# A change to a kernel

A Trainium2 kernel in raw Bass. Each change is traced through the code before it is run; then its result is given, and at the end why.

## The inputs

From the reference program:

~~~python
kernel_name = 'mk_adj_resnorm_d1_adj_r2_208f80'
_drawn_inputs = setup_inputs
def setup_inputs(seed: int=0):
    np.random.seed(seed)
    _w = jnp.asarray
    def _rec_inputs():
        import jax
        import jax.numpy as jnp
        _gk = jax.random.key(seed)
        x = 0.0001732 + 1 * jax.random.normal(jax.random.fold_in(_gk, 1), (5120, 64), jnp.float32)
        _a = jax.random.bernoulli(jax.random.fold_in(_gk, 2), 0.00078125, (5120, 5120))
        _af = _a.astype(jnp.float32)
        _af = _af * jax.random.uniform(jax.random.fold_in(_gk, 3), (5120, 5120), jnp.float32, 0.05, 0.02)
        adj = _af
        return (x, adj)
    x, adj = _rec_inputs()
    def _L0_gnn_setup():
        import jax, jax.numpy as jnp
        import numpy as np
        N_USERS = 2048
        N_ITEMS = 3072
        EMB = 64
        LN_EPS = 1e-05
        key = jax.random.key(seed)
        ks = jax.random.split(key, 10)
        N = N_USERS + N_ITEMS
        ego = jax.random.normal(ks[0], (N, EMB), jnp.float32)
        adj = (jax.random.uniform(ks[1], (N, N), jnp.float32) < 0.01).astype(jnp.float32) * 0.02
        xav = float(np.sqrt(6.0 / (EMB + EMB)))
        W_u = jax.random.uniform(ks[2], (EMB, EMB), jnp.float32, -xav, xav)
        W_i = jax.random.uniform(ks[3], (EMB, EMB), jnp.float32, -xav, xav)
        diag_u = jax.random.uniform(ks[4], (N_USERS,), jnp.float32, 0.99, 1.01)
        diag_i = jax.random.uniform(ks[5], (N_ITEMS,), jnp.float32, 0.99, 1.01)
        par_u = jax.random.uniform(ks[6], (2,), jnp.float32, 0.0, 0.99)
        par_i = jax.random.uniform(ks[7], (2,), jnp.float32, 0.0, 0.99)
        ln_gamma = jnp.ones((EMB,), jnp.float32)
        ln_beta = jnp.zeros((EMB,), jnp.float32)
        return {'ego_embeddings': ego, 'adj': adj, 'W_u': W_u, 'diag_u': diag_u, 'par_u': par_u, 'W_i': W_i, 'diag_i': diag_i, 'par_i': par_i, 'ln_gamma': ln_gamma, 'ln_beta': ln_beta}
    _L0_gnn_all = _L0_gnn_setup()
    _L0_gnn_in = {k: v for k, v in _L0_gnn_all.items() if k in ('W_u', 'diag_u', 'par_u', 'W_i', 'diag_i', 'par_i', 'ln_gamma', 'ln_beta')}
    del _L0_gnn_all
    return {'x': x, 'adj': adj, 'L0_gnn_W_u': _L0_gnn_in['W_u'], 'L0_gnn_diag_u': _L0_gnn_in['diag_u'], 'L0_gnn_par_u': _L0_gnn_in['par_u'], 'L0_gnn_W_i': _L0_gnn_in['W_i'], 'L0_gnn_diag_i': _L0_gnn_in['diag_i'], 'L0_gnn_par_i': _L0_gnn_in['par_i'], 'L0_gnn_ln_gamma': _L0_gnn_in['ln_gamma'], 'L0_gnn_ln_beta': _L0_gnn_in['ln_beta']}
def setup_inputs(seed=0):
    import zlib
    import numpy as np
    out = dict(_drawn_inputs(seed))
    spreads = {'L0_gnn_ln_gamma': (1.0, 0.2), 'L0_gnn_ln_beta': (0.0, 0.1)}
    factors = {'L0_gnn_diag_u': 8.0, 'L0_gnn_W_i': 6.328, 'L0_gnn_diag_i': 8.0}
    for name, (base, spread) in spreads.items():
        noise = np.random.default_rng([zlib.crc32(name.encode()), seed]).standard_normal(out[name].shape)
        drawn = base * np.exp(spread * noise) if base else spread * noise
        out[name] = jnp.asarray(drawn.astype(out[name].dtype))
    for name, factor in factors.items():
        out[name] = (out[name] * factor).astype(out[name].dtype)
    return out
~~~

## The kernel

This version passes the check below.

~~~python
from contextlib import ExitStack
import concourse.bass as bass
from concourse import mybir
F32 = mybir.dt.float32
BF16 = mybir.dt.bfloat16
ALU = mybir.AluOpType
ACT = mybir.ActivationFunctionType
AX_X = mybir.AxisListType.X
P = 128
S = 32
R = P // S
V = 4
QUAD = P * V
BLOCK = 512
M = BLOCK // P
EPS = 1e-5
MOVES = {
    "vector": [(0, 0), (1, 1), (2, 2), (3, 3), (0, 1), (2, 3)],
    "scalar": [(1, 0), (3, 2), (0, 2), (1, 3), (2, 0), (3, 1)],
    "dma": [(0, 3), (1, 2), (2, 1), (3, 0)],
}
def build(nc, x, adj, W_u, diag_u, par_u, W_i, diag_i, par_i, gamma, beta, out):
    N, D = x.shape
    NU = diag_u.shape[0]
    QUADS = N // QUAD
    PAIRS = QUADS // 2
    LAST = PAIRS - 1
    VQ = 2 * LAST
    BLOCKS = N // BLOCK
    UQ = NU // QUAD
    UP = UQ // 2
    G = 2 * V
    assert N % (2 * QUAD) == 0 and N % BLOCK == 0 and NU % (2 * QUAD) == 0 and 2 * D == P
    x_rows = x.rearrange("(q p v) f -> p q v f", p=P, v=V)
    out_rows = out.rearrange("(q p v) f -> p q v f", p=P, v=V)
    adj_rows = adj.rearrange("(q p v) c -> q p v c", p=P, v=V)
    with ExitStack() as ctx:
        def sb(name, shape, dt=F32):
            return ctx.enter_context(nc.sbuf_tensor(name, shape, dt))
        def sem(name):
            return ctx.enter_context(nc.semaphore(name))
        raw = sb("raw", [P, QUADS, V, BLOCK])
        adjT = sb("adjT", [P, QUADS, R, QUAD])
        squares = sb("squares", [P, 2, R, QUAD])
        x_sb = sb("x_sb", [P, QUADS, V, D])
        e_sb = sb("e_sb", [P, QUADS, V, D])
        tT_sb = sb("tT_sb", [P, BLOCK])
        t_sb = sb("t_sb", [P, M, D])
        ident = sb("ident", [P, P])
        centre = sb("centre", [P, 2, D])
        w2 = sb("w2", [P, 2, P])
        zeros = sb("zeros", [P, 512], BF16)
        scale = sb("scale", [P, QUADS, V])
        par = sb("par", [P, 2, 2])
        par01 = sb("par01", [P, 2])
        gb = sb("gb", [P, 2, D])
        eps = sb("eps", [P, 1])
        stat = sb("stat", [P, PAIRS, 7, G])
        xT = adjT[:, 2 * LAST:QUADS, :, :].rearrange("p q i n -> p (q i) n")[:, 0:PAIRS, :]
        yT = e_sb[:, :, :, :].rearrange("p (b q) v f -> p b (q v f)", q=2)
        hT = raw[:, 0:2, :, :].rearrange("p q v c -> p (q v) c")[:, 0:PAIRS, :]
        h_ps = ctx.enter_context(nc.psum_tensor("h_ps", [P, PAIRS, 512], F32))
        t_ps = ctx.enter_context(nc.psum_tensor("t_ps", [P, BLOCK], F32))
        tr_ps = ctx.enter_context(nc.psum_tensor("tr_ps", [P, 2, 512], F32))
        raw_loaded = [sem(f"raw_loaded{q}") for q in range(QUADS)]
        x_loaded = sem("x_loaded")
        w_loaded = sem("w_loaded")
        scale_loaded = sem("scale_loaded")
        gb_loaded = sem("gb_loaded")
        w2_zeroed = sem("w2_zeroed")
        ident_zeroed = sem("ident_zeroed")
        ident_ready = sem("ident_ready")
        centre_set = sem("centre_set")
        centre_ready = sem("centre_ready")
        constants_ready = sem("constants_ready")
        xT_done = sem("xT_done")
        xT_copied = sem("xT_copied")
        yT_done = sem("yT_done")
        yT_copied = sem("yT_copied")
        y_done = sem("y_done")
        y_scaled = sem("y_scaled")
        par_ready = sem("par_ready")
        scale_ready = sem("scale_ready")
        e_ready = sem("e_ready")
        x2_ready = sem("x2_ready")
        quad_gathered = sem("quad_gathered")
        pair_spread = sem("pair_spread")
        quad_squared = sem("quad_squared")
        vector_moved = sem("vector_moved")
        scalar_moved = sem("scalar_moved")
        dma_moved = [sem(f"dma_moved{k}") for k in range(2)]
        tile_turned = sem("tile_turned")
        tile_stored = sem("tile_stored")
        gather_done = sem("gather_done")
        gather_copied = sem("gather_copied")
        t_turned = sem("t_turned")
        t_ready = sem("t_ready")
        hT_copied = sem("hT_copied")
        h_centred = sem("h_centred")
        squared1 = sem("squared1")
        summed1 = sem("summed1")
        rooted1 = sem("rooted1")
        inverted1 = sem("inverted1")
        scaled1 = sem("scaled1")
        times_gamma = sem("times_gamma")
        affine_done = sem("affine_done")
        summed2 = sem("summed2")
        centred2 = sem("centred2")
        squared2 = sem("squared2")
        varied2 = sem("varied2")
        rooted2 = sem("rooted2")
        inverted2 = sem("inverted2")
        out_ready = sem("out_ready")
        out_stored = sem("out_stored")
        block = ctx.enter_context(nc.Block())
        def wait(eng, s, n):
            if not isinstance(n, int) or n > 0:
                eng.wait_ge(s, n)
        def couple(b, c):
            return 2 * b + c // 2, 2 * (c % 2)
        def part(q, k, i, to):
            return squares[S * i:S * i + S, k, to, :], adjT[S * to:S * to + S, q, i, :]
        @block.sync
        def _(sp):
            def load(j, q):
                if q < VQ:
                    wait(sp, quad_squared, (j - 1) * VQ + q + 1)
                else:
                    wait(sp, tile_turned, (j - 1) * G + V * (q - VQ + 1))
                sp.dma_start(raw[:, q, :, :], adj_rows[q, :, :, bass.ds(j * BLOCK, BLOCK)])\
                    .then_inc(raw_loaded[q], 16)
            def move(j, q):
                for i, to in MOVES["dma"]:
                    src, dst = part(q, q % 2, i, to)
                    sp.dma_start(dst, src).then_inc(dma_moved[q % 2], 16)
            sp.dma_start(x_sb[:, :, :, :], x_rows).then_inc(x_loaded, 16)
            sp.wait_ge(w2_zeroed, 1)
            for k, w in enumerate((W_u, W_i)):
                for a in range(2):
                    sp.dma_start(w2[D * a:D * a + D, k, D * a:D * a + D], w).then_inc(w_loaded, 16)
            for q in range(QUADS):
                load(0, q)
            def whole_block(j):
                for q in range(QUADS):
                    load(j + 1, q)
                    if q < VQ:
                        move(j, q)
            whole_block(0)
            with sp.Fori(1, BLOCKS - 1) as j:
                whole_block(j)
            for q in range(VQ):
                sp.wait_ge(quad_squared, (BLOCKS - 1) * VQ + q + 1)
                move(BLOCKS - 1, q)
            for b in range(PAIRS):
                sp.wait_ge(out_ready, b + 1)
                sp.dma_start(out_rows[:, 2 * b:2 * b + 2, :, :], e_sb[:, 2 * b:2 * b + 2, :, :])\
                    .then_inc(out_stored, 16)
            sp.wait_ge(out_stored, 16 * PAIRS)
        @block.gpsimd
        def _(pool):
            nc.gpsimd.memset(ident[:, :], 0.0).then_inc(ident_zeroed, 1)
            nc.gpsimd.memset(w2[:, :, :], 0.0).then_inc(w2_zeroed, 1)
            pool.wait_ge(ident_zeroed, 1)
            nc.gpsimd.affine_select(out=ident[:, :], in_=ident[:, :], compare_op=ALU.not_equal, fill=1.0,
                                    base=0, pattern=[[-1, P]], channel_multiplier=1).then_inc(ident_ready, 1)
            for b in range(PAIRS):
                pool.wait_ge(y_scaled, b + 1)
                s = e_sb[:, 2 * b:2 * b + 2, :, :]
                nc.gpsimd.tensor_tensor(s, s, x_sb[:, 2 * b:2 * b + 2, :, :], ALU.add).then_inc(e_ready, 1)
            for k, g in enumerate((gamma, beta)):
                pool.dma_start(gb[:, k, :], g.partition_broadcast(P)).then_inc(gb_loaded, 16)
            pool.wait_ge(e_ready, PAIRS)
            x2 = x_sb[:, :, :, :].rearrange("p q v f -> p (q v) f")
            nc.gpsimd.tensor_tensor(x2, x2, x2, ALU.add).then_inc(x2_ready, 1)
            pool.wait_ge(gb_loaded, 16 * 2)
            pool.wait_ge(x2_ready, 1)
            nc.gpsimd.tensor_tensor(x2, x2, gb[:, 1:2, :].to_broadcast([P, QUADS * V, D]), ALU.add)\
                .then_inc(x2_ready, 1)
            nc.gpsimd.memset(centre[:, :, :], 0.0).then_inc(centre_set, 1)
            pool.wait_ge(centre_set, 1)
            for a in range(2):
                nc.gpsimd.memset(centre[D * a:D * a + D, a, :], -1.0 / D).then_inc(centre_set, 1)
            pool.wait_ge(centre_set, 3)
            cc = centre[:, :, :].rearrange("p a f -> p (a f)")
            nc.gpsimd.tensor_tensor(cc, cc, ident[:, :], ALU.add).then_inc(centre_ready, 1)
            for b in range(PAIRS):
                pool.wait_ge(scaled1, b + 1)
                if b == 0:
                    pool.wait_ge(x2_ready, 2)
                z = e_sb[:, 2 * b:2 * b + 2, :, :].rearrange("p q v f -> p (q v) f")
                nc.gpsimd.tensor_tensor(z, z, gb[:, 0:1, :].to_broadcast([P, G, D]), ALU.mult).then_inc(times_gamma, 1)
                pool.wait_ge(times_gamma, b + 1)
                nc.gpsimd.tensor_tensor(z, z, x2[:, G * b:G * b + G, :], ALU.add).then_inc(affine_done, 1)
        @block.scalar
        def _(act):
            for k, p in enumerate((par_u, par_i)):
                act.dma_start(par[:, k, :], p.partition_broadcast(P)).then_inc(scale_loaded, 16)
            for a, b, d in ((0, UQ, diag_u), (UQ, QUADS, diag_i)):
                act.dma_start(scale[:, a:b, :], d.rearrange("(q p v) -> p q v", p=P, v=V)).then_inc(scale_loaded, 16)
            for b in range(PAIRS):
                act.wait_ge(xT_done, b + 1)
                nc.scalar.copy(xT[:, b, :], h_ps[:, b, :]).then_inc(xT_copied, 1)
            for b in range(PAIRS):
                act.wait_ge(yT_done, b + 1)
                nc.scalar.copy(yT[:, b, :], h_ps[:, b, :]).then_inc(yT_copied, 1)
            def move(j, q):
                act.wait_ge(quad_squared, j * VQ + q + 1)
                for i, to in MOVES["scalar"]:
                    src, dst = part(q, q % 2, i, to)
                    last = nc.scalar.copy(dst, src)
                last.then_inc(scalar_moved, 1)
            def store(j, u):
                act.wait_ge(tile_turned, j * G + u + 1)
                nc.scalar.copy(adjT[:, VQ + u // V, :, P * (u % V):P * (u % V) + P],
                               tr_ps[:, u % 2, :].rearrange("p (m r) -> p m r", r=P)).then_inc(tile_stored, 1)
            for q in range(VQ):
                move(0, q)
            with act.Fori(1, BLOCKS) as j:
                for u in range(G):
                    store(j - 1, u)
                for q in range(VQ):
                    move(j, q)
            for u in range(G):
                store(BLOCKS - 1, u)
            act.wait_ge(constants_ready, 2)
            def rows(b):
                return e_sb[:, 2 * b:2 * b + 2, :, :].rearrange("p q v f -> p (q v f)")
            def root(b, of, to):
                return nc.scalar.activation(stat[:, b, to, :], stat[:, b, of, :], ACT.Sqrt,
                                            bias=eps[:, :], scale=1.0 / D)
            for n in range(PAIRS + 2):
                if n < PAIRS:
                    act.wait_ge(pair_spread, PAIRS * (BLOCKS - 1) + n + 1)
                    nc.scalar.copy(hT[:, n, :], h_ps[:, n, :]).then_inc(hT_copied, 1)
                    act.wait_ge(h_centred, n + 1)
                    nc.scalar.activation(rows(n), h_ps[:, n, :], ACT.Square).then_inc(squared1, 1)
                    act.wait_ge(summed1, n + 1)
                    root(n, 0, 1).then_inc(rooted1, 1)
                if 0 <= n - 1 < PAIRS:
                    act.wait_ge(centred2, n)
                    nc.scalar.activation(h_ps[:, n - 1, :], rows(n - 1), ACT.Square).then_inc(squared2, 1)
                if 0 <= n - 2:
                    act.wait_ge(varied2, n - 1)
                    root(n - 2, 4, 5).then_inc(rooted2, 1)
        @block.vector
        def _(dve):
            nc.vector.memset(zeros[:, :], 0.0).then_inc(constants_ready, 1)
            nc.vector.memset(eps[:, :], EPS).then_inc(constants_ready, 1)
            dve.wait_ge(scale_loaded, 16 * 4)
            nc.vector.tensor_tensor(par01[:, :], par[:, :, 0], par[:, :, 1], ALU.mult).then_inc(par_ready, 1)
            dve.wait_ge(par_ready, 1)
            for k, (a, b) in enumerate(((0, UQ), (UQ, QUADS))):
                nc.vector.tensor_scalar(scale[:, a:b, :], scale[:, a:b, :], par01[:, k:k + 1], None,
                                        ALU.mult).then_inc(scale_ready, 1)
            dve.wait_ge(scale_ready, 2)
            for b in range(PAIRS):
                dve.wait_ge(y_done, b + 1)
                s = scale[:, 2 * b:2 * b + 2, :].rearrange("p q v -> p (q v)").unsqueeze(2).to_broadcast([P, G, D])
                nc.vector.tensor_tensor(e_sb[:, 2 * b:2 * b + 2, :, :].rearrange("p q v f -> p (q v) f"),
                                        h_ps[:, b, :].rearrange("p (g f) -> p g f", f=D), s,
                                        ALU.mult).then_inc(y_scaled, 1)
            def square(j, q):
                k = q % 2
                dve.wait_ge(raw_loaded[q], 16 * (j + 1))
                if isinstance(j, int) and j == 0:
                    dve.wait_ge(quad_gathered, q + 1)
                elif k == 0:
                    dve.wait_ge(pair_spread, (j - 1) * PAIRS + q // 2 + 1)
                n = j * VQ + q - 1
                wait(dve, vector_moved, n)
                wait(dve, scalar_moved, n)
                wait(dve, dma_moved[k], 16 * len(MOVES["dma"]) * (j * (VQ // 2) + q // 2))
                nc.vector.transpose(squares[:, k, :, :].rearrange("p t (a r) -> p a t r", r=S),
                                    raw[:, q, :, :].rearrange("p v (m t c) -> p (v m) t c", t=R, c=S))\
                    .then_inc(quad_squared, 1)
            def move(j, q):
                dve.wait_ge(quad_squared, j * VQ + q + 1)
                for i, to in MOVES["vector"]:
                    src, dst = part(q, q % 2, i, to)
                    last = nc.vector.tensor_copy(dst, src)
                last.then_inc(vector_moved, 1)
            def finish_t(j):
                dve.wait_ge(gather_done, j + 1)
                nc.vector.tensor_copy(tT_sb[:, :], t_ps[:, :]).then_inc(gather_copied, 1)
                for half in range(2):
                    dve.wait_ge(t_turned, 2 * j + half + 1)
                    nc.vector.tensor_reduce(
                        t_sb[:, 2 * half:2 * half + 2, :],
                        tr_ps[:, half, 0:2 * P].rearrange("p (m s f) -> p m f s", m=2, s=2),
                        AX_X, ALU.add).then_inc(t_ready, 1)
            def whole_block(j):
                for q in range(VQ):
                    square(j, q)
                    move(j, q)
                finish_t(j)
            whole_block(0)
            with dve.Fori(1, BLOCKS) as j:
                whole_block(j)
            def over_row(b, k):
                return stat[:, b, k, :].unsqueeze(2).to_broadcast([P, G, D])
            def bank(b):
                return h_ps[:, b, :].rearrange("p (g f) -> p g f", f=D)
            def rows(b):
                return e_sb[:, 2 * b:2 * b + 2, :, :].rearrange("p q v f -> p (q v) f")
            def first_norm(b):
                dve.wait_ge(squared1, b + 1)
                nc.vector.tensor_reduce(stat[:, b, 0, :], rows(b), AX_X, ALU.add).then_inc(summed1, 1)
                dve.wait_ge(rooted1, b + 1)
                nc.vector.reciprocal(stat[:, b, 2, :], stat[:, b, 1, :]).then_inc(inverted1, 1)
                dve.wait_ge(inverted1, b + 1)
                nc.vector.tensor_tensor(rows(b), bank(b), over_row(b, 2), ALU.mult).then_inc(scaled1, 1)
            def second_mean(b):
                dve.wait_ge(affine_done, b + 1)
                nc.vector.tensor_reduce(stat[:, b, 3, :], rows(b), AX_X, ALU.add).then_inc(summed2, 1)
                dve.wait_ge(summed2, b + 1)
                nc.vector.scalar_tensor_tensor(rows(b), over_row(b, 3), -1.0 / D, rows(b), ALU.mult, ALU.add)\
                    .then_inc(centred2, 1)
            def second_norm(b):
                dve.wait_ge(squared2, b + 1)
                nc.vector.tensor_reduce(stat[:, b, 4, :], bank(b), AX_X, ALU.add).then_inc(varied2, 1)
                dve.wait_ge(rooted2, b + 1)
                nc.vector.reciprocal(stat[:, b, 6, :], stat[:, b, 5, :]).then_inc(inverted2, 1)
                dve.wait_ge(inverted2, b + 1)
                nc.vector.tensor_tensor(rows(b), rows(b), over_row(b, 6), ALU.mult).then_inc(out_ready, 1)
            for n in range(PAIRS + 2):
                if n < PAIRS:
                    first_norm(n)
                if 0 <= n - 1 < PAIRS:
                    second_mean(n - 1)
                if 0 <= n - 2:
                    second_norm(n - 2)
        @block.tensor
        def _(pe):
            pe.wait_ge(ident_ready, 1)
            pe.wait_ge(x_loaded, 16)
            for b in range(PAIRS):
                for c in range(4):
                    q, v = couple(b, c)
                    last = nc.tensor.transpose(h_ps[:, b, P * c:P * c + P],
                                               x_sb[:, q, v:v + 2, :].rearrange("p v f -> p (v f)"), ident[:, :])
                last.then_inc(xT_done, 1)
            pe.wait_ge(w_loaded, 16 * 4)
            for b in range(PAIRS):
                pe.wait_ge(xT_copied, b + 1)
                nc.tensor.matmul(h_ps[:, b, :], w2[:, 0 if b < UP else 1, :], xT[:, b, :],
                                 start=True, stop=True).then_inc(yT_done, 1)
            for b in range(PAIRS):
                pe.wait_ge(yT_copied, b + 1)
                for c in range(4):
                    last = nc.tensor.transpose(h_ps[:, b, P * c:P * c + P], yT[:, b, P * c:P * c + P], ident[:, :])
                last.then_inc(y_done, 1)
            def gather(j, b, c):
                q, v = couple(b, c)
                if c % 2 == 0:
                    pe.wait_ge(raw_loaded[q], 16 * (j + 1))
                for k in range(2):
                    last = nc.tensor.matmul(t_ps[D * k:D * k + D, :], e_sb[:, q, v + k, :], raw[:, q, v + k, :],
                                            start=(b == 0 and c == 0), stop=(b == LAST and c == 3))
                if b == LAST and c == 3:
                    last.then_inc(gather_done, 1)
                elif c % 2 == 1 and b < LAST and isinstance(j, int):
                    last.then_inc(quad_gathered, 1)
            def turn_tile(j, u):
                if u >= 2:
                    pe.wait_ge(tile_stored, j * G + u - 1)
                for m in range(M):
                    last = nc.tensor.transpose(tr_ps[:, u % 2, P * m:P * m + P],
                                               raw[:, VQ + u // V, u % V, P * m:P * m + P], ident[:, :])
                last.then_inc(tile_turned, 1)
            def turn_t(j, half):
                if half == 0:
                    pe.wait_ge(gather_copied, j + 1)
                pe.wait_ge(tile_stored, j * G + half + 1)
                for m in range(2):
                    last = nc.tensor.transpose(tr_ps[:, half, P * m:P * m + P],
                                               tT_sb[:, P * (2 * half + m):P * (2 * half + m + 1)], ident[:, :])
                last.then_inc(t_turned, 1)
            def spread(j, b, m):
                if m == 0 and b < LAST:
                    pe.wait_ge(vector_moved, j * VQ + 2 * b + 2)
                    pe.wait_ge(scalar_moved, j * VQ + 2 * b + 2)
                    for k in range(2):
                        pe.wait_ge(dma_moved[k], 16 * len(MOVES["dma"]) * (j * (VQ // 2) + b + 1))
                if m == 0 and b == LAST:
                    pe.wait_ge(tile_stored, (j + 1) * G)
                for k in range(2):
                    if b < LAST:
                        cols = adjT[:, 2 * b + k, :, :].rearrange("p i (v m r) -> p m v i r", v=V, m=M)[:, m, :, :, :]
                    else:
                        cols = adjT[:, 2 * b + k, m, :]
                    last = nc.tensor.matmul(h_ps[D * k:D * k + D, b, :], t_sb[:, m, :], cols,
                                            start=False, stop=(m == M - 1), skip_group_check=True)
                if m == M - 1:
                    last.then_inc(pair_spread, 1)
            def turn_over(j, more):
                def gather_more(c):
                    if more:
                        gather(j + 1, 0, c)
                turn_tile(j, 0)
                turn_tile(j, 1)
                turn_t(j, 0)
                turn_t(j, 1)
                gather_more(0)
                for half in range(2):
                    pe.wait_ge(t_ready, 2 * j + half + 1)
                    turn_tile(j, 2 + half)
                gather_more(1)
                turn_tile(j, 4)
                spread(j, 0, 0)
                turn_tile(j, 5)
                gather_more(2)
                spread(j, 0, 1)
                turn_tile(j, 6)
                gather_more(3)
                spread(j, 0, 2)
                turn_tile(j, 7)
                spread(j, 0, 3)
            for b in range(PAIRS):
                pe.wait_ge(e_ready, b + 1)
                for c in range(4):
                    gather(0, b, c)
            pe.wait_ge(constants_ready, 2)
            for b in range(PAIRS):
                nc.tensor.matmul(h_ps[:, b, :], zeros[:, 0:P], zeros[:, :], start=True, stop=True)
            with pe.Fori(1, BLOCKS) as j:
                turn_over(j - 1, True)
                for b in range(1, PAIRS):
                    for c in range(4):
                        gather(j, b, c)
                        spread(j - 1, b, c)
            def centre_h(b):
                if b == 0:
                    pe.wait_ge(centre_ready, 1)
                pe.wait_ge(hT_copied, b + 1)
                rows = h_ps[:, b, :].rearrange("p (s v f) -> p v s f", s=2, v=V)
                for v in range(V):
                    last = nc.tensor.matmul(rows[:, v, :, :], hT[:, b, P * v:P * v + P], centre[:, :, :],
                                            start=True, stop=True)
                last.then_inc(h_centred, 1)
            turn_over(BLOCKS - 1, False)
            for b in range(1, PAIRS):
                for m in range(M):
                    spread(BLOCKS - 1, b, m)
                centre_h(b - 1)
            centre_h(LAST)
_NAMES = ["x", "adj", "L0_gnn_W_u", "L0_gnn_diag_u", "L0_gnn_par_u", "L0_gnn_W_i", "L0_gnn_diag_i",
          "L0_gnn_par_i", "L0_gnn_ln_gamma", "L0_gnn_ln_beta"]
def kernel(**inputs):
    import numpy as np
    import concourse.bacc as bacc
    from concourse.bass_utils import run_bass_kernel_spmd
    nc = bacc.Bacc("TRN2", target_bir_lowering=False, num_devices=1)
    arrays, args = {}, []
    for name in _NAMES:
        a = np.ascontiguousarray(inputs[name])
        arrays[f"in_{name}"] = a
        args.append(nc.dram_tensor(f"in_{name}", a.shape, mybir.dt.from_np(a.dtype), kind="ExternalInput").ap())
    out = nc.dram_tensor("out_0", inputs["x"].shape, F32, kind="ExternalOutput").ap()
    build(nc, *args, out)
    r = run_bass_kernel_spmd(nc, [arrays], core_ids=[0])
    return r.results[0]["out_0"]
~~~

## The check

Each version is built for the chip and then run in the instruction-level simulator with its race detector on. The run must end, and the outputs must be finite and agree with the reference within bounds. A version can fail by a data race, a semaphore race, a deadlock, NaN or inf, wrong values, a read of memory that it has not written, or a refusal by the build. The simulator fills memory that was never written with NaN and refuses most reads of bytes that still belong to an earlier tile. The race detector takes semaphore waits and drains, with what follows from them, as order. Queue order serves between TensorE's matmuls and transposes, except in the row-tile case below; on another engine it does not order a compute instruction's write after an earlier compute instruction's read, whatever the distance. It also counts as data races, when nothing orders them, two engines on one PSUM bank and 32-partition quadrant, reads included; two matmuls from different row tiles of one tiling mode into one bank and quadrant; and two Pool instructions in which different Q7 cores both read or both write the same 16 partitions, the cores being counted from each operand's start partition. A wait on an engine's compute instruction covers its earlier compute instructions. Most reads of SBUF or PSUM bytes last written under another tensor's name are refused, padding included.

## Change 1, to the kernel above

~~~diff
--- before.py
+++ after.py
@@ -14,6 +14,7 @@
 BLOCK = 512
 M = BLOCK // P
 EPS = 1e-5
+T_AFTER = 5
 MOVES = {
     "vector": [(0, 0), (1, 1), (2, 2), (3, 3), (0, 1), (2, 3)],
     "scalar": [(1, 0), (3, 2), (0, 2), (1, 3), (2, 0), (3, 1)],
@@ -213,15 +214,19 @@
                 act.wait_ge(tile_turned, j * G + u + 1)
                 nc.scalar.copy(adjT[:, VQ + u // V, :, P * (u % V):P * (u % V) + P],
                                tr_ps[:, u % 2, :].rearrange("p (m r) -> p m r", r=P)).then_inc(tile_stored, 1)
-            for q in range(VQ):
+            for q in range(T_AFTER + 1):
                 move(0, q)
             with act.Fori(1, BLOCKS) as j:
                 for u in range(G):
                     store(j - 1, u)
-                for q in range(VQ):
+                for q in range(T_AFTER + 1, VQ):
+                    move(j - 1, q)
+                for q in range(T_AFTER + 1):
                     move(j, q)
             for u in range(G):
                 store(BLOCKS - 1, u)
+            for q in range(T_AFTER + 1, VQ):
+                move(BLOCKS - 1, q)
             act.wait_ge(constants_ready, 2)
             def rows(b):
                 return e_sb[:, 2 * b:2 * b + 2, :, :].rearrange("p q v f -> p (q v f)")
@@ -292,7 +297,8 @@
                 for q in range(VQ):
                     square(j, q)
                     move(j, q)
-                finish_t(j)
+                    if q == T_AFTER:
+                        finish_t(j)
             whole_block(0)
             with dve.Fori(1, BLOCKS) as j:
                 whole_block(j)
~~~

### Trace

1. Hunks, in order.
   - Module constant `T_AFTER = 5`.
   - ACT: `move(0, q)` now runs for q 0..5. In the loop, after the eight `store(j - 1, u)`, come `move(j - 1, 6..7)` and then `move(j, 0..5)`. After the last stores come `move(BLOCKS - 1, 6..7)`. Touched: `squares`, `adjT`, `tr_ps`, `quad_squared`, `scalar_moved`, `tile_stored`.
   - DVE: `finish_t(j)` runs after `move(j, 5)` instead of after `move(j, 7)`. Touched: `t_ps`, `tT_sb`, `tr_ps`, `t_sb`, `gather_copied`, `t_ready`.

2. Shapes: N=5120, QUADS=10, PAIRS=5, VQ=8, BLOCKS=10, G=8. ACT's order of moves is 0:0..5, 0:6..7, 1:0..5, and so on to 9:6..7. That is 80 increments in the old order, so `scalar_moved` = 8j+q+1 still means move (j,q).

3. Can DVE starve on squares 6 and 7, which ACT now serves late? `square(j,6)` waits `scalar_moved` for 8j+5 and `square(j,7)` for 8j+6. Moves 0..5 give exactly 8j+6 before any store of block j. With T_AFTER=5 the count fits with nothing to spare.

4. `square(j+1,0)` waits for 8j+7, that is ACT's `move(j,6)`, behind `store(j,7)`, which needs `tile_turned` 8j+8. On PE, `turn_tile(j,7)` is preceded by `t_ready` 2j+2, `spread(j,0,*)` and `gather(j+1,0,*)`. The t_ready increments now precede square 6; the spread needs only counts 8j+2 and DMA moves of quads 0 and 1; the gather needs raw quads 0 and 1 of block j+1, loaded after `quad_squared` 8j+1 and 8j+2. None of these depends on `move(j,6)`, so no cycle is found here.

5. Does `finish_t(j)` wait for something DVE has still to do? It needs `gather_done` j+1. For j=0, PE gathers all quads without a square. For j=5, PE interleaves `gather(5,b,c)` with `spread(4,b,c)`; b=3 wants vector and scalar counts 40. DVE's were made before block 5; ACT's move(4,7) follows stores of block 4 and needs only `quad_squared` 40. SP's loads of raw 8 and 9 for block 5 need `tile_turned` 36 and 40, from `turn_over(4)`.

6. `finish_t(j)` then waits `t_turned`. `turn_t(j,0)` wants `tile_stored` 8j+1, and ACT reaches `store(j,0)` after moves (j,0..5), whose `quad_squared` 8j+6 comes before finish_t. That closes for j=0, 5 and 9. For SP, load(j+1,6) waits on square(j,6), which follows finish_t, while raw 0 and 1 were issued earlier.

7. Could a square be overwritten while delayed ACT still reads it? Slot 0 holds (j,6); its next writer `square(j+1,0)` waits for 8j+7. Slot 1 holds (j,7); `square(j+1,1)` waits for 8j+8. Both are exact covers of the late moves. Vector counts are the same, and the DMA wait at (j+1,0) is 64*(4j+4), all four slot-0 quads of block j.

8. Is the `t_sb` write now too early for `spread(j-1,4,3)`, issued after `gather(j,4,3)`? `gather_done` alone would not cover it. The reduce waits `t_turned` 2j+1, raised by `turn_t(j,0)`, later on PE; a wait on an engine's compute instruction covers its earlier compute instructions. `tT_sb`'s old readers, turn_t(j-1), precede `gather_done`.

9. PSUM banks: the Trainium skill's PSUM page counts any two engines on one bank and quadrant as a collision. DVE reads `tr_ps[half]` after `turn_t`, which waited for `tile_stored` of that half; ACT's next read needs `turn_tile(j,2+half)`, behind `t_ready`. DVE's `t_ps` read ends before `gather_copied`, which PE awaits before `gather(j+1,0,0)`. ACT's moves touch SBUF only.

10. Did PE lean on `t_ready` meaning that all moves were over? `spread` for b<4 waits for its vector, scalar and DMA counts explicitly, up to 8j+8 at b=3. The write of `adjT` quad 6 by the late ACT move follows `square(j,6)`, which waited `pair_spread` 5(j-1)+4, so the old spread has read it.

11. Tail: the spread at (9,3,0) wants 80; ACT issues moves 9:6 and 9:7 before `constants_ready` and the norm loop. hT overlays raw 0 and 1; ACT has seen `quad_squared` 80 and then waits `pair_spread` 46, behind the last gathers on those quads. DVE's norms begin after move(9,7), and its new order leaves the sums the same.

12. Operands are unchanged; `j - 1` as a loop expression goes straight to `wait_ge`, and slices use static q. The riskiest new access is ACT's late read of `squares` slot 0 for (j,6), closed by `wait(dve, scalar_moved, n)` at 8j+7. The next is the `t_sb` write, closed by `t_turned`. No fault was found; a pass is forecast.

Verdict before the run: it passes the check (chance of passing: 95 in 100).

### Result

The version passed the check.

## Why change 1 passed

A near version deadlocked:

~~~text
DeadlockException: Deadlock detected!
simulate(): machine quiescent with 23 timeline(s) still parked — deadlock:
  core 0 I-105: parked on SemWait { wait: SyncWait { sync_type: semaphore, id: 132, ant_name: Some("quad_squared"), wait_mode: sem_ge_imm, wait_value: Some(7), wait_reg: None }, receive_overhead_ns: 0 }
  core 0 I-1125: parked on SemWait { wait: SyncWait { sync_type: semaphore, id: 138, ant_name: Some("tile_stored"), wait_mode: sem_ge_reg, wait_value: None, wait_reg: Some("PE_tmp_1122") }, receive_overhead_ns: 29 }
[cut]
~~~

From that version to this one:

~~~diff
--- before.py
+++ after.py
@@ -215,13 +215,17 @@
                 nc.scalar.copy(adjT[:, VQ + u // V, :, P * (u % V):P * (u % V) + P],
                                tr_ps[:, u % 2, :].rearrange("p (m r) -> p m r", r=P)).then_inc(tile_stored, 1)
-            for q in range(VQ):
+            for q in range(T_AFTER + 1):
                 move(0, q)
             with act.Fori(1, BLOCKS) as j:
                 for u in range(G):
                     store(j - 1, u)
-                for q in range(VQ):
+                for q in range(T_AFTER + 1, VQ):
+                    move(j - 1, q)
+                for q in range(T_AFTER + 1):
                     move(j, q)
             for u in range(G):
                 store(BLOCKS - 1, u)
+            for q in range(T_AFTER + 1, VQ):
+                move(BLOCKS - 1, q)
             act.wait_ge(constants_ready, 2)
             def rows(b):
~~~

The change could most easily have broken in the cycle between ACT and DVE. With `finish_t` after square 5, DVE waits for `t_turned`. PE's `turn_t(j, 0)` first waits for `tile_stored` at 8j+1, and that increment comes from ACT's `store(j, 0)`. ACT must therefore reach its stores without needing square 6. `for q in range(T_AFTER + 1): move(0, q)`, and the same range for `move(j, q)` in the loop, ensure this: the last wait before the stores is `quad_squared` 8j+6, which DVE posts before `finish_t(j)`.

The near version kept `for q in range(VQ)` on ACT. Its message shows a wait for `quad_squared` 7, which is 0·8+6+1: square 6 of block 0 was never made. ACT's `move(0, 6)` waits for that value, and so does SP's `load(1, 6)`; the printed line does not name the engine. The other printed wait is on `tile_stored` with a PE register, likely the one in `turn_t(0, 0)`. Square 6 stood behind `finish_t(0)`, which stood behind that turn, which stood behind ACT's store, which stood behind `move(0, 6)`.

The postponed moves stay safe. `square(j, 7)` needs `scalar_moved` 8j+6, exactly what moves 0..5 supply, and `square(j+1, 0)` waits for 8j+7 before it rewrites the slot that `move(j, 6)` reads. The deciding rule, that each engine's queue stops at an unmet wait, is visible in the code and the message.

The trace in hindsight. The forecast was right. Step 6 decided it: ACT reaches `store(j,0)` after moves 0..5, needing only `quad_squared` 8j+6. Step 3 supplied the other half, `scalar_moved` 8j+6 for square 7. Step 4 has one slip: it says `turn_tile(j,7)` is preceded by "`spread(j,0,*)`". Only m=0, 1 and 2 precede it; `spread(j, 0, 3)` follows. The semaphore waits for that pair stand at m=0, so the conclusion holds. The other counts recompute: 36 and 40 in step 5, 8j+7 and 8j+8 in step 7, 5(j-1)+4 in step 10, 80 and 46 in step 11. The pass settles the cycle doubts of steps 3 to 6 in the simulator; a chip run is not run. Step 12 named a slot-reuse access as riskiest, while the near version broke on the cycle closed in step 6.

To carry over. When a block that waits on another engine is moved earlier in one queue, list what that other engine needs in turn, and check that every queue in the chain reaches its increment without work now placed behind the moved block. Then recount the slot-reuse waits for any work postponed to make that so.
